# A change to a kernel

A Trainium2 kernel in raw Bass. Each change is traced through the code before it is run; then its result is given, and at the end why.

## The reference

~~~python
import numpy as np
import jax
import jax.numpy as jnp
def _softmax(x, axis=-1):
    return jax.nn.softmax(x, axis=axis)
def _gelu(x):
    return jax.nn.gelu(x, approximate=True)
def _silu(x):
    return jax.nn.silu(x)
def _sigmoid(x):
    return jax.nn.sigmoid(x)
def _layernorm(x, axis=-1, eps=1e-05):
    m = jnp.mean(x, axis=axis, keepdims=True)
    v = jnp.var(x, axis=axis, keepdims=True)
    return (x - m) / jnp.sqrt(v + eps)
def _scatter_add(tgt, idx, src, axis=0):
    return tgt.at[idx].add(src)
def _segment_sum(src, seg, n):
    return jax.ops.segment_sum(src, seg, n)
kernel_name = 'mk_flamingo_gated_d1_seqx_r4_c2dca7'
def setup_inputs(seed: int=0):
    np.random.seed(seed)
    _w = jnp.asarray
    def _rec_inputs():
        import jax
        import jax.numpy as jnp
        _rk = jax.random.key(seed)
        x = 7.22e-05 + 1 * jax.random.normal(jax.random.fold_in(_rk, 1), (32, 256, 256), jnp.float32)
        _lenS = 256 - jax.random.randint(jax.random.fold_in(_rk, 7), (32,), 0, max(1, 256 // 4) + 1, jnp.int32)
        _lenS2 = 77 - jax.random.randint(jax.random.fold_in(_rk, 8), (32,), 0, max(1, 77 // 4) + 1, jnp.int32)
        _ctx_768P = jax.random.normal(jax.random.fold_in(_rk, 11), (32, 16, 192), jnp.float32)
        _ctx_768c = jax.random.dirichlet(jax.random.fold_in(_rk, 511), 0.3 * jnp.ones((16,), jnp.float32), (32, 77))
        _ctx_768t = jnp.einsum('bsk,bkd->bsd', _ctx_768c, _ctx_768P)
        _ctx_768t = _ctx_768t * jax.lax.rsqrt(jnp.mean(jnp.square(_ctx_768t)) + 1e-12) * 0.953939
        ctx_768 = 2.09791e-05 + 1.00001 * (_ctx_768t + 0.3 * jax.random.normal(jax.random.fold_in(_rk, 611), (32, 77, 192), jnp.float32))
        _g = jax.random.normal(jax.random.fold_in(_rk, 9001), (2, 1), jnp.float32)
        _g = jnp.sign(_g) * jnp.maximum(jnp.abs(_g), 1.0) + (_g == 0) * 1.0
        g_xattn = _g[0]
        g_ffn = _g[1]
        return (x, ctx_768, g_xattn, g_ffn)
    x, ctx_768, g_xattn, g_ffn = _rec_inputs()
    def _L0_xattn_setup():
        import jax, jax.numpy as jnp
        import numpy as np
        HEADS = 8
        DIM_HEAD = 64
        SCALE = DIM_HEAD ** (-0.5)
        key = jax.random.key(seed)
        ks = jax.random.split(key, 7)
        b, n, m = (4, 512, 256)
        qd, cd, inner = (256, 192, HEADS * DIM_HEAD)
        s = lambda fan_in: 1.0 / np.sqrt(fan_in)
        return {'x': jax.random.normal(ks[0], (b, n, qd), jnp.float32), 'context': jax.random.normal(ks[1], (b, m, cd), jnp.float32), 'Wq': jax.random.normal(ks[2], (qd, inner), jnp.float32) * s(qd), 'Wk': jax.random.normal(ks[3], (cd, inner), jnp.float32) * s(cd), 'Wv': jax.random.normal(ks[4], (cd, inner), jnp.float32) * s(cd), 'Wout': jax.random.normal(ks[5], (inner, qd), jnp.float32) * s(inner), 'bout': jax.random.normal(ks[6], (qd,), jnp.float32) * 0.01}
    _L0_xattn_all = _L0_xattn_setup()
    _L0_xattn_in = {k: v for k, v in _L0_xattn_all.items() if k in ('Wq', 'Wk', 'Wv', 'Wout', 'bout')}
    del _L0_xattn_all
    def _L0_ffn_setup():
        import jax, jax.numpy as jnp
        import numpy as np
        B, S, D = (2, 256, 256)
        H = 128
        E = 16
        K = 2
        HS = 2 * H
        ROUTE_SCALE = 1.0
        def _gated_mlp_act(y):
            u, g = jnp.split(y, 2, axis=-1)
            return u * jax.nn.silu(g)
        key = jax.random.key(seed)
        ks = jax.random.split(key, 6)
        s = 0.02
        return {'x': jax.random.normal(ks[0], (B, S, D), dtype=jnp.float32), 'Wg': jax.random.normal(ks[1], (E, D), dtype=jnp.float32) * s, 'W1': jax.random.normal(ks[2], (E, D, 2 * H), dtype=jnp.float32) * s, 'W2': jax.random.normal(ks[3], (E, H, D), dtype=jnp.float32) * s, 'Ws1': jax.random.normal(ks[4], (D, 2 * HS), dtype=jnp.float32) * s, 'Ws2': jax.random.normal(ks[5], (HS, D), dtype=jnp.float32) * s}
    _L0_ffn_all = _L0_ffn_setup()
    _L0_ffn_in = {k: v for k, v in _L0_ffn_all.items() if k in ('Wg', 'W1', 'W2', 'Ws1', 'Ws2')}
    del _L0_ffn_all
    return {'x': x, 'ctx_768': ctx_768, 'g_xattn': g_xattn, 'g_ffn': g_ffn, 'L0_xattn_Wq': _L0_xattn_in['Wq'], 'L0_xattn_Wk': _L0_xattn_in['Wk'], 'L0_xattn_Wv': _L0_xattn_in['Wv'], 'L0_xattn_Wout': _L0_xattn_in['Wout'], 'L0_xattn_bout': _L0_xattn_in['bout'], 'L0_ffn_Wg': _L0_ffn_in['Wg'], 'L0_ffn_W1': _L0_ffn_in['W1'], 'L0_ffn_W2': _L0_ffn_in['W2'], 'L0_ffn_Ws1': _L0_ffn_in['Ws1'], 'L0_ffn_Ws2': _L0_ffn_in['Ws2']}
def reference(x, ctx_768, g_xattn, g_ffn, L0_xattn_Wq, L0_xattn_Wk, L0_xattn_Wv, L0_xattn_Wout, L0_xattn_bout, L0_ffn_Wg, L0_ffn_W1, L0_ffn_W2, L0_ffn_Ws1, L0_ffn_Ws2):
    import jax
    import jax.numpy as jnp
    def _L0_xattn_ref(x, context, Wq, Wk, Wv, Wout, bout):
        import jax, jax.numpy as jnp
        import numpy as np
        HEADS = 8
        DIM_HEAD = 64
        SCALE = DIM_HEAD ** (-0.5)
        b, n, _ = x.shape
        m = context.shape[1]
        q = (x @ Wq).reshape(b, n, HEADS, DIM_HEAD)
        k = (context @ Wk).reshape(b, m, HEADS, DIM_HEAD)
        v = (context @ Wv).reshape(b, m, HEADS, DIM_HEAD)
        sim = jnp.einsum('bihd,bjhd->bhij', q, k) * SCALE
        attn = jax.nn.softmax(sim, axis=-1)
        out = jnp.einsum('bhij,bjhd->bihd', attn, v).reshape(b, n, HEADS * DIM_HEAD)
        return out @ Wout + bout
    def _L0_ffn_ref(x, Wg, W1, W2, Ws1, Ws2):
        import jax, jax.numpy as jnp
        import numpy as np
        B, S, D = (2, 256, 256)
        H = 128
        E = 16
        K = 2
        HS = 2 * H
        ROUTE_SCALE = 1.0
        def _gated_mlp_act(y):
            u, g = jnp.split(y, 2, axis=-1)
            return u * jax.nn.silu(g)
        x_shape = x.shape
        xf = x.reshape(-1, D)
        scores = jax.nn.softmax(xf @ Wg.T, axis=-1)
        wk, idx = jax.lax.top_k(scores, K)
        wk = wk * ROUTE_SCALE
        cw = jnp.sum(jax.nn.one_hot(idx, E, dtype=xf.dtype) * wk[..., None], axis=1)
        h = _gated_mlp_act(jnp.einsum('td,edh->teh', xf, W1))
        z = jnp.einsum('te,teh,ehd->td', cw, h, W2)
        ys = _gated_mlp_act(xf @ Ws1) @ Ws2
        return (z + ys).reshape(x_shape)
    x = x + jnp.tanh(g_xattn[0]) * _L0_xattn_ref(_layernorm(x, axis=-1), ctx_768, L0_xattn_Wq, L0_xattn_Wk, L0_xattn_Wv, L0_xattn_Wout, L0_xattn_bout)
    x = x + jnp.tanh(g_ffn[0]) * _L0_ffn_ref(_layernorm(x, axis=-1), L0_ffn_Wg, L0_ffn_W1, L0_ffn_W2, L0_ffn_Ws1, L0_ffn_Ws2)
    return x
_drawn_inputs = setup_inputs
def setup_inputs(seed=0):
    import zlib
    import numpy as np
    out = dict(_drawn_inputs(seed))
    spreads = {}
    factors = {'L0_xattn_bout': 7.78,
     'L0_ffn_Wg': 8.0,
     'L0_ffn_W1': 8.0,
     'L0_ffn_W2': 8.0,
     'L0_ffn_Ws1': 3.845,
     'L0_ffn_Ws2': 3.829}
    for name, (base, spread) in spreads.items():
        noise = np.random.default_rng([zlib.crc32(name.encode()), seed]).standard_normal(out[name].shape)
        drawn = base * np.exp(spread * noise) if base else spread * noise
        out[name] = jnp.asarray(drawn.astype(out[name].dtype))
    for name, factor in factors.items():
        out[name] = (out[name] * factor).astype(out[name].dtype)
    return out
~~~

## The kernel

This version passes the check below. Parts that the changes do not touch are left out, as marked.

~~~python
from contextlib import ExitStack
from itertools import islice
import concourse.bass as bass
from concourse import mybir
ALU = mybir.AluOpType
ACT = mybir.ActivationFunctionType
AX = mybir.AxisListType
F32 = mybir.dt.float32
F32R = mybir.dt.float32r
BF16 = mybir.dt.bfloat16
I32 = mybir.dt.int32
P = 128
B, N, D = 32, 256, 256
# ... lines 14 to 16 left out
E, HID = 16, 128
HS = 2 * HID
T = B * N
TILES = T // P
DC = D // P
# ... lines 22 to 27 left out
SLOT_TILES = TILES + E
PAIRS = SLOT_TILES // 2
ROW = 2 * D + 4
WHALF = DC * D + D
# ... lines 32 to 34 left out
SLOT_ROWS = E // 2 * REGION
ROWS = SLOT_ROWS + P
LN_EPS = 1e-5
SCALE = DH ** -0.5
MPAR = DC * GB * HK
KP = 96
def wait(eng, sem, value):
    if not isinstance(value, int) or value > 0:
        eng.wait_ge(sem, value)
def f32(ap):
    return ap.bitcast(F32)
def products(nc, out, pairs, start=True, stop=True):
    last = None
    for n, (lh, ll, rh, rl) in enumerate(pairs):
        nc.tensor.matmul(out, lh, rh, start=start and n == 0, stop=False)
        nc.tensor.matmul(out, lh, rl, start=False, stop=False)
        last = nc.tensor.matmul(out, ll, rh, start=False, stop=stop and n == len(pairs) - 1)
    return last
# ... lines 53 to 86 left out
def attention_tensors(nc, c, ctx):
# ... lines 88 to 94 left out
    a.xT_raw = [sb(f"xT_raw{i}", [P, DC, N]) for i in range(2)]
    a.xT = [[sb(f"xT{i}_{s}", [P, DC, N], F32R) for s in ("hi", "lo")] for i in range(2)]
# ... lines 97 to 111 left out
def load_group(sp, c, a, g):
    sp.dma_start(a.ctx_raw[:, 0, :], c.ctxT[0:P, bass.ds(g * GK, GK)]).then_inc(a.ctx_in, 16)
    for first in (0, CD - P):
        sp.dma_start(a.ctx_raw[first:first + CD - P, 1, :], c.ctxT[P:CD, bass.ds(g * GK, GK)]).then_inc(a.ctx_in, 16)
def load_x_side(sp, c, a, b, par):
    sp.dma_start(a.xT_raw[par][:, :, :],
                 c.xT[:, bass.ds(b * N, N)].rearrange("(c p) n -> p c n", p=P)).then_inc(a.xT_in[par], 16)
    sp.dma_start(a.ctxb_raw[par][:, 0, :], c.ctxT[0:P, bass.ds(b * CK, CK)]).then_inc(a.ctxb_in[par], 16)
    for first in (0, CD - P):
        sp.dma_start(a.ctxb_raw[par][first:first + CD - P, 1, :], c.ctxT[P:CD, bass.ds(b * CK, CK)]
                     ).then_inc(a.ctxb_in[par], 16)
def load_x(sp, c, a, b, par):
    sp.dma_start(a.x_tok[par][:, :, :], c.x[bass.ds(b * N, N), :].rearrange("(i p) d -> p i d", p=P)
                 ).then_inc(a.x_in[par], 16)
def high(nc, out, source, done):
    nc.scalar.activation(out, source, ACT.Copy).then_inc(done, 1)
def low(nc, lo, hi, source, done):
    nc.vector.tensor_tensor(lo, source, f32(hi), ALU.subtract).then_inc(done, 1)
def high_group(nc, act, a, g):
    act.wait_ge(a.ctx_in, 48 * (g + 1))
    wait(act, a.K_done, 4 * g)
# ... lines 133 to 156 left out
def make_K(nc, pe, c, a, n, pair):
    wait(pe, a.M_lo, 4 * n)
    out, cols = a.ps_proj[1][:, 0:GK], slice(pair * P, (pair + 1) * P)
    products(nc, out, [(c.wk_hi[:, 0, cols], c.wk_lo[:, 0, cols], a.ctxM[0][:, 0, :], a.ctxM[1][:, :])], stop=False)
    stacked(nc, out, c.wk_hi[:, 1, cols], c.wk_lo[:, 1, cols], a.ctxM[0][:, 1, :]).then_inc(a.K_done, 1)
def make_M(nc, pe, c, a, n, pair, k):
    pe.wait_ge(a.K_lo, n + 1)
    wait(pe, a.M_lo, 4 * n + k - 1)
    h, cc = 2 * pair + k // 2, k % 2
    products(nc, a.ps_proj[cc][:, 0:GK], [
        (c.wq_hi[:, h, cc * P:(cc + 1) * P], c.wq_lo[:, h, cc * P:(cc + 1) * P],
         a.kT[0][:, :], a.kT[1][:, :])]).then_inc(a.M_done, 1)
def high_K(nc, act, a, n):
    act.wait_ge(a.K_done, n + 1)
    wait(act, a.M_done, 4 * n)
# ... lines 172 to 175 left out
def M_out(a, s, parity, cc, h):
    region = a.M[s][:, bass.ds(parity * MPAR + cc * GB * HK, GB * HK)]
# ... lines 178 to 187 left out
def prepare(nc, c, a):
    XB = 3
    with ExitStack() as ctx:
# ... lines 191 to 211 left out
        with nc.Block() as block:
# ... lines 213 to 239 left out
            def _(pool):
# ... lines 241 to 252 left out
                nc.gpsimd.memset(c.blank[:, 0:2 * D], 0.0).then_inc(c.blank_made, 1)
                nc.gpsimd.memset(c.blank[:, 2 * D:2 * D + 2].bitcast(I32), FAR).then_inc(c.blank_made, 1)
                nc.gpsimd.memset(c.blank[:, 2 * D + 2:], 0.0).then_inc(c.blank_made, 1)
# ... lines 256 to 335 left out
def attend(nc, c, a):
    with ExitStack() as ctx:
# ... lines 338 to 356 left out
        def M_at(s, parity, cc, q, lo, size):
            return M[s][:, bass.ds(parity * MPAR + (cc * GB + q) * HK + lo, size)]
# ... lines 359 to 368 left out
        with nc.Block() as block:
            @block.sync
            def _(sp):
                def store(b, par):
                    sp.wait_ge(x1_done, 2 * b + 2)
                    sp.dma_start(c.x1[bass.ds(b * N, N), :].rearrange("(i p) d -> p i d", p=P),
                                 x1_tok[par][:, :, :]).then_inc(x1_out[par], 16)
                def blank_rows(dram):
                    sp.dma_start(dram[SLOT_ROWS:ROWS, :], c.blank[:, :]).then_inc(c.blanked, 16)
                def body(g, first, last):
                    for q in range(GB):
# ... lines 380 to 387 left out
                        if not (last and q == GB - 1):
                            wait(sp, x1_done, 2 * b)
# ... lines 390 to 394 left out
                blank_rows(c.rows1)
# ... lines 396 to 422 left out
            def _(pe):
                def scores(b, g, q, i):
                    wait(pe, sub_done, 2 * b + i)
                    xs = xT[q % 2]
                    for half in range(2):
                        last = products(nc, ps_s[:, half, 0:HALF], [
                            (xs[0][:, k, i * P:(i + 1) * P], xs[1][:, k, i * P:(i + 1) * P],
                             M_at(0, g % 2, k, q, half * HALF, HALF), M_at(1, g % 2, k, q, half * HALF, HALF))
                            for k in range(DC)])
                    last.then_inc(score_done, 1)
                def attend_values(b):
                    pe.wait_ge(PT_lo, 4 * b + 4)
                    pe.wait_ge(V_lo, b + 1)
                    wait(pe, x1_done, 2 * b)
                    for k in range(2):
                        for pr in range(2):
                            pair = 2 * k + pr
                            last = products(nc, ps_o[k][:, pr * N:(pr + 1) * N], [
# ... lines 441 to 444 left out
                def project_out(b):
                    pe.wait_ge(OT_lo, 2 * b + 2)
                    for i in range(2):
                        products(nc, ps_o[i][:, 0:D], [
                            (OT[0][:, k, i * P:(i + 1) * P], OT[1][:, k, i * P:(i + 1) * P],
                             c.wo_hi[:, k, :], c.wo_lo[:, k, :]) for k in range(4)]).then_inc(out_done, 1)
                def make_V(b, par, m_units):
# ... lines 452 to 454 left out
                    products(nc, out, [(hi[:, 0, :], ctxb[par][1][:, :], c.wv_hi[:, 0, :], c.wv_lo[:, 0, :])],
# ... lines 456 to 458 left out
                def transpose_probs(b, i):
                    pe.wait_ge(normed, 2 * b + i + 1)
                    for j in range(2):
                        wait(pe, PT_lo, 4 * b + 2 * i + j - 1)
# ... lines 463 to 470 left out
                def body(g, first, last):
                    for q in range(GB):
# ... lines 473 to 477 left out
                        if not last:
                            wait(pe, V_lo, 0 if first and q == 0 else b)
# ... lines 480 to 509 left out
            def _(act):
                def exponentials(b, i):
                    act.wait_ge(sub_done, 2 * b + i + 1)
                    nc.scalar.activation(prob[i][:, :], prob[i][:, :], ACT.Exp,
                                         scale=c.rstd1[:, bass.ds(2 * b + i, 1)]).then_inc(exp_done, 1)
# ... lines 515 to 525 left out
                def body(g, first, last):
                    for q in range(GB):
                        b = GB * g + q
                        if not (last and q == GB - 1):
                            wait(act, score_done, 2 * b)
                            wait(act, V_done, b)
# ... lines 532 to 551 left out
            def _(v):
                S = ps_s[:, :, 0:HALF].rearrange("p a (h k) -> p a h k", h=4)
                def subtract_max(b, i):
# ... lines 555 to 558 left out
                    wait(v, PT_done, 4 * b + 2 * i - 2)
# ... lines 560 to 562 left out
                def sums(b, i):
                    v.wait_ge(exp_done, 2 * b + i + 1)
                    wait(v, normed, 2 * b + i - 1)
# ... lines 566 to 572 left out
                def residual(b, b_half, par):
                    v.wait_ge(biased, b + 1)
                    wait(v, x1_out[par], 16 * b_half)
                    for i in range(2):
# ... lines 577 to 580 left out
                        nc.vector.bn_stats(c.stats2[:, bass.ds((2 * b + i) * 6, 6)],
# ... lines 582 to 616 left out
def mix(nc, c):
    STEPS = TILES // 4
    NX = 5
    NW = 2
    K2 = CHOICES * E
    with ExitStack() as ctx:
# ... lines 623 to 625 left out
        ws1 = [sb(f"ws1_{s}", [P, DC, 2 * HS], F32R) for s in ("hi", "lo")]
        ws2 = [sb(f"ws2_{s}", [P, 2, D], F32R) for s in ("hi", "lo")]
        wg_raw, wg = sb("wg_raw", [P, DC, E]), sb("wg", [P, DC, 2 * E], F32R)
        row = [sb(f"row{i}", [P, 4, ROW]) for i in range(NX)]
        spare = row[NX - 1][:, :, :].rearrange("p i d -> p (i d)")
        ws1_raw = spare[:, 0:DC * 2 * HS].rearrange("p (k h) -> p k h", k=DC)
        ws2_raw = spare[:, DC * 2 * HS:DC * 2 * HS + 2 * D].rearrange("p (k h) -> p k h", k=2)
        yT = [[sb(f"cyT{i}_{s}", [P, DC, 512], F32R) for s in ("hi", "lo")] for i in range(2)]
# ... lines 634 to 636 left out
        after, ones = sb("after", [P, P], BF16), sb("ones", [P, P], BF16)
        keep, tile_start = sb("keep", [P, 4 * E]), sb("tile_start", [P, 1])
        start, reached, sign = sb("start", [P, K2]), sb("reached", [P, K2]), sb("sign", [P, K2])
        tokens = sb("tokens", [P, TILES], I32)
        logits, rest = sb("logits", [P, 4, E]), sb("rest", [P, 4, E])
        equal, order = sb("equal", [P, 4 * E]), sb("order", [P, 4 * E])
        top = [sb(f"top{k}", [P, 4]) for k in range(CHOICES)]
        mask = [sb(f"mask{i}", [P, 4, CHOICES, E], BF16) for i in range(2)]
        signed = [sb(f"signed{i}", [P, 4, CHOICES, E], BF16) for i in range(2)]
        gap, half, over = (sb(name, [P, 4, E + 1]) for name in ("gap", "half", "over"))
# ... lines 647 to 650 left out
        zeros, passed = sb("zeros_e", [P, E]), sb("passed", [P, K2])
# ... lines 652 to 654 left out
        ps_h = [ps(f"ps_ch{i}", [P, 512]) for i in range(3)]
        ps_o = [ps(f"ps_co{i}", [P, 2, D]) for i in range(2)]
        ps_r = ps("ps_r", [P, 512])
        ps_l = ps_r[:, 0:4 * 2 * E].rearrange("p (t e) -> p t e", t=4)
        ps_before, ps_count = ps_r[:, 256:256 + 4 * K2], ps_r[:, 384:384 + K2]
        ps_table = ps_r[0:1, 0:2 * CHOICES * SLOT_TILES]
        x1_in = [sem(f"cx_in{i}") for i in range(NX)]
        scattered = [sem(f"scattered{i}") for i in range(NX)]
# ... lines 663 to 669 left out
        g_done, u_done, silu_done, a_done = sem("g_done"), sem("u_done"), sem("csilu_done"), sem("ca_done")
        aT_hi, aT_lo, o_done, added = sem("caT_hi"), sem("caT_lo"), sem("co_done"), sem("added")
        l_done, masked, gap_ready, tanh_done = sem("l_done"), sem("masked"), sem("gap_ready"), sem("tanh_done2")
        ranked, counted, placed, chain = sem("ranked"), sem("counted"), sem("placed"), sem("chain")
        table_ready, table_rows, tails_ready = sem("table_ready"), sem("table_rows"), sem("tails_ready")
# ... lines 675 to 679 left out
        def by_choice(t):
            return t[:, :].rearrange("p (k e) -> p k e", e=E)
        def tail_of(G):
            return row[G % NX][:, :, 2 * D:]
        with nc.Block() as block:
            @block.sync
            def _(sp):
                def load_weights(e):
                    wait(sp, w_lo, e - NW + 1)
                    at, raw = raw_in[e % NW], w_raw[e % NW]
                    sp.dma_start(raw[:, 0:DC * D].rearrange("p (k h) -> p k h", k=DC),
                                 c.W1[e].rearrange("(k p) h -> p k h", p=P)).then_inc(at, 16)
                    sp.dma_start(raw[:, DC * D:WHALF], c.W2[e]).then_inc(at, 16)
                def load_rows(G):
                    u = G % NX
                    wait(sp, scattered[u], 64 * (G // NX))
# ... lines 696 to 706 left out
                sp.wait_ge(ws_lo, 2)
                load_rows(4)
                for G in range(STEPS):
                    if NX <= G + 3 < STEPS:
                        load_rows(G + 3)
                    if G + NW < STEPS:
                        load_weights(G + NW)
                sp.wait_ge(tails_ready, 1)
                blank_tails(nc, sp, nc.sync, c, c.rows1, 1, range(E // 2), c.blanked1)
            @block.gpsimd
            def _(pool):
                g = nc.gpsimd
                exact = dict(allow_small_or_imprecise_dtypes=True)
                steps = [0]
                def link(ins):
                    steps[0] += 1
# ... lines 723 to 730 left out
                for regions in (start, reached):
                    link(g.iota(regions[:, :].rearrange("p (k e o) -> p k e o", k=CHOICES, o=2),
                                [[0, CHOICES], [REGION, E // 2], [REGION - 1, 2]], base=0, channel_multiplier=0,
# ... lines 734 to 738 left out
                g.tensor_tensor(ws1[1][:, :, :], ws1_raw, f32(ws1[0][:, :, :]), ALU.subtract).then_inc(ws_lo, 1)
                pool.wait_ge(ws_hi, 2)
                g.tensor_tensor(ws2[1][:, :, :], ws2_raw, f32(ws2[0][:, :, :]), ALU.subtract).then_inc(ws_lo, 1)
                link(g.iota(tile_start[:, :], [[0, 1]], base=0, channel_multiplier=P, **exact))
                link(g.memset(zeros[:, :], 0.0))
                def note(G):
                    wait(pool, scattered[G % NX], 64 * (G // NX))
# ... lines 746 to 752 stand in the diff
                    pool.wait_ge(noted, G + 1)
                    for i in range(4):
                        if i % 2 == 0:
                            pool.wait_ge(added, 2 * G + i // 2 + 1)
                        t = 4 * G + i
                        pool.indirect_dma_start(c.rows1, bass.IndirectOffsetOnAxis(slot1[:, t:t + 1], 0),
                                                row[G % NX][:, i, :], None).then_inc(scattered[G % NX], 16)
                for G in range(STEPS + 1):
                    if G < STEPS:
# ... lines 762 to 765 left out
                for u in range(NX):
                    pool.wait_ge(scattered[u], 64 * len(range(u, STEPS, NX)))
            @block.tensor
            def _(pe):
                def transpose_y(G):
                    pe.wait_ge(y_ready, G + 1)
                    wait(pe, yT_lo, 2 * G)
                    for k in range(DC):
                        for i in range(4):
                            last = nc.tensor.transpose(ps_y[k][:, i * P:(i + 1) * P],
                                                       row[G % NX][:, i, D + k * P:D + (k + 1) * P], c.ident[:, :])
                        last.then_inc(yT_done, 1)
                def score(G):
                    pe.wait_ge(yT_lo, 2 * G + 2)
                    wait(pe, counted, G)
                    hi, lo = yT[G % 2]
                    for i in range(4):
                        token, out = slice(i * P, (i + 1) * P), ps_l[:, i, :]
                        for k in range(DC):
                            nc.tensor.matmul(out, hi[:, k, token], wg[:, k, :], start=k == 0, stop=False)
# ... lines 786 to 802 stand in the diff
                    nc.tensor.matmul(ps_before, after[:, :], m, start=True, stop=False)
                    for d in range(1, 4):
                        nc.tensor.matmul(ps_before[:, d * K2:], ones[:, :], m[:, 0:(4 - d) * K2],
                                         start=False, stop=d == 3)
                    for t in range(4):
                        last = nc.tensor.matmul(ps_count, ones[:, :], m[:, t * K2:(t + 1) * K2],
                                                start=t == 0, stop=t == 3)
                    last.then_inc(ranked, 1)
                def down(G):
                    p = G % 2
                    pe.wait_ge(aT_lo, 2 * G + 2)
                    for b in range(2):
                        wait(pe, added, 2 * (G - 1) + b + 1)
                        for i in (2 * b, 2 * b + 1):
                            last = products(nc, ps_o[b][:, i % 2, :], [
                                (aT[p][0][:, n, i * P:(i + 1) * P], aT[p][1][:, n, i * P:(i + 1) * P],
                                 ws2[0][:, n, :], ws2[1][:, n, :]) for n in range(2)])
                        last.then_inc(o_done, 1)
                transpose_y(0)
                pe.wait_ge(wg_ready, 1)
# ... lines 823 to 838 stand in the diff
                                            table[0:SLOT_TILES, column:column + 1], c.ident[0:SLOT_TILES, 0:SLOT_TILES],
                                            start=True, stop=True)
                last.then_inc(table_rows, 1)
            @block.scalar
            def _(act):
                def high_yT(G):
                    wait(act, u_done, 2 * (G - 1))
                    wait(act, l_done, G - 1)
                    for k in range(DC):
                        act.wait_ge(yT_done, 2 * G + k + 1)
                        nc.scalar.activation(yT[G % 2][0][:, k, :], ps_y[k][:, :], ACT.Copy).then_inc(yT_hi, 1)
                def silu(G, n):
                    j = 4 * G + 2 * n
                    act.wait_ge(g_done, 2 * G + n + 1)
                    wait(act, aT_lo, 2 * G + n - 1)
                    nc.scalar.activation(a[n][:, :], ps_h[j % 3][:, :], ACT.Silu).then_inc(silu_done, 1)
                def high_aT(G, n):
                    act.wait_ge(a_done, 2 * G + n + 1)
                    wait(act, o_done, 2 * (G - 1))
# ... lines 858 to 864 left out
                def normalise(G):
                    act.wait_ge(x1_in[G % NX], 16 * (G // NX + 1))
                    for i in range(4):
                        t = 4 * G + i
                        last = nc.scalar.activation(row[G % NX][:, i, D:2 * D], row[G % NX][:, i, 0:D], ACT.Identity,
# ... lines 870 to 872 left out
                nc.scalar.activation(wg[:, :, 0:E], wg_raw[:, :, :], ACT.Copy).then_inc(wg_hi, 1)
# ... lines 874 to 878 left out
                nc.scalar.activation(ws1[0][:, :, :], ws1_raw, ACT.Copy).then_inc(ws_hi, 1)
# ... lines 880 to 884 left out
                for G in range(STEPS):
                    if G + 1 < STEPS:
                        high_yT(G + 1)
                    high_weights(G)
                    halves(G)
                    silu(G, 0)
                    if G + 2 < STEPS:
                        normalise(G + 2)
                    high_aT(G, 0)
                    silu(G, 1)
                    high_aT(G, 1)
                act.wait_ge(tails_ready, 1)
                blank_tails(nc, act, nc.scalar, c, c.rows1, 1, range(E // 2, E), c.blanked1)
            @block.vector
            def _(v):
                V = nc.vector
                steps = [0]
                def link(ins):
                    steps[0] += 1
                    ins.then_inc(chain, 1)
                    v.wait_ge(chain, steps[0])
                def low_yT(G):
                    for k in range(DC):
                        v.wait_ge(yT_hi, 2 * G + k + 1)
                        V.tensor_tensor(yT[G % 2][1][:, k, :], ps_y[k][:, :], f32(yT[G % 2][0][:, k, :]),
                                        ALU.subtract).then_inc(yT_lo, 1)
                def choose(G):
                    v.wait_ge(l_done, G + 1)
                    at = ps_l
                    link(V.tensor_copy(logits[:, :, :], at[:, :, 0:E]))
                    link(V.tensor_tensor(logits[:, :, :], at[:, :, E:], logits[:, :, :], ALU.add))
                    source = logits
                    for k in range(CHOICES):
                        link(V.tensor_reduce(top[k][:, :], source[:, :, :], AX.X, ALU.max))
                        link(V.tensor_tensor(by_tile(equal), source[:, :, :], per_tile(top[k], E), ALU.is_equal))
                        link(V.tensor_tensor_scan(order[:, :], keep[:, :], equal[:, :], 0.0, ALU.mult, ALU.add))
                        chosen = V.scalar_tensor_tensor(mask[G % 2][:, :, k, :], by_tile(order), 1.0, by_tile(equal),
                                                        ALU.is_equal, ALU.mult)
                        if k == 0:
                            link(chosen)
                            link(V.scalar_tensor_tensor(rest[:, :, :], mask[G % 2][:, :, 0, :], -3e38, logits[:, :, :],
                                                        ALU.mult, ALU.add))
                            source = rest
                        else:
                            link(chosen)
                    V.tensor_tensor(signed[G % 2][:, :, :, :].rearrange("p t k e -> p t (k e)"),
                                    mask[G % 2][:, :, :, :].rearrange("p t k e -> p t (k e)"),
                                    sign[:, :].unsqueeze(1).broadcast_to((P, 4, K2)), ALU.mult).then_inc(masked, 1)
                def gaps(G):
                    V.tensor_tensor(gap[:, :, 0:E], logits[:, :, :], per_tile(top[0], E), ALU.subtract
                                    ).then_inc(gap_ready, 1)
                    V.tensor_tensor(gap[:, :, E], top[1][:, :], top[0][:, :], ALU.subtract).then_inc(gap_ready, 1)
                def weigh(G):
                    v.wait_ge(tanh_done, G + 1)
                    link(V.tensor_scalar(over[:, :, :], half[:, :, :], -1.0, 1.0, ALU.mult, ALU.add))
                    link(V.reciprocal(over[:, :, :], over[:, :, :]))
# ... lines 941 to 951 stand in the diff
                                         ALU.add))
                    V.tensor_tensor(reached[:, :], ps_count, reached[:, :], ALU.add).then_inc(counted, 1)
                    v.wait_ge(counted, G + 1)
                    link(V.tensor_tensor(spot[:, :, :], spot[:, :, :],
                                         mask[G % 2][:, :, :, :].rearrange("p t k e -> p t (k e)"), ALU.mult))
                    with nc.allow_low_precision(reason="one whole number, the other terms are zero"):
                        V.tensor_reduce(tail_of(G)[:, :, 1].bitcast(I32), spot[:, :, 0:E], AX.X, ALU.add
                                        ).then_inc(placed, 1)
                        V.tensor_reduce(slot1[:, 4 * G:4 * G + 4], spot[:, :, E:], AX.X, ALU.add
                                        ).then_inc(placed, 1)
                def low_aT(G, n):
                    v.wait_ge(aT_hi, 2 * G + n + 1)
                    V.tensor_tensor(aT[G % 2][1][:, n, :], a[n][:, :], f32(aT[G % 2][0][:, n, :]),
                                    ALU.subtract).then_inc(aT_lo, 1)
                def multiply(G, n):
                    j = 4 * G + 2 * n + 1
                    v.wait_ge(silu_done, 2 * G + n + 1)
                    v.wait_ge(u_done, 2 * G + n + 1)
                    V.tensor_tensor(a[n][:, :], ps_h[j % 3][:, :], a[n][:, :], ALU.mult).then_inc(a_done, 1)
                def add_x1(G):
                    for b in range(2):
                        v.wait_ge(o_done, 2 * G + b + 1)
                        base = row[G % NX][:, 2 * b:2 * b + 2, 0:D]
                        V.tensor_tensor(base, ps_o[b][:, :, :], base, ALU.add).then_inc(added, 1)
                def tails():
                    link(V.tensor_scalar(back[:, :], sign[:, :], (P - 1) / 2, -(P - 1) / 2, ALU.mult, ALU.add))
                    V.tensor_tensor(c.tails[:, :], reached[0:1, :], back[0:1, :], ALU.add).then_inc(tails_ready, 1)
                def tables():
# ... lines 980 to 985 left out
                    for k in range(CHOICES):
                        mine = slice(k * E, (k + 1) * E)
# ... lines 988 to 990 left out
                    link(V.tensor_scalar(table[:, 0:CHOICES], table[:, 0:CHOICES], float(E - 1), float(WROW), ALU.min,
# ... lines 992 to 1001 left out
                    V.scalar_tensor_tensor(table[:, CHOICES:], by_choice(passed)[:, :, E - 1], float(SLOT_ROWS),
                                           table[:, CHOICES:], ALU.mult, ALU.add).then_inc(table_ready, 1)
                    link(V.memset(c.weights_at[:, :], 0))
                rstd_steps(nc, v, stats, mean2[:, :], rstd2[:, :], var2[:, :], chain2, root_ready, root_done)
                V.scalar_tensor_tensor(shift2[:, :], mean2[:, :], -1.0, rstd2[:, :], ALU.mult, ALU.mult
                                       ).then_inc(ln_ready, 1)
                v.wait_ge(wg_hi, 1)
# ... lines 1009 to 1029 stand in the diff
                v.wait_ge(table_rows, 1)
                V.tensor_copy(c.weights_at[:, 2:2 + CHOICES * SLOT_TILES], ps_table[:, 0:CHOICES * SLOT_TILES])
                V.tensor_copy(c.rows_at[:, :], ps_table[:, CHOICES * SLOT_TILES:])
def blank_tails(nc, eng, queue, c, dram, choice, experts, done):
    for first in experts[::4]:
        with ExitStack() as registers:
            held = [registers.enter_context(eng.register(f"tail_{choice}_{first + i}")) for i in range(4)]
# ... lines 1037 to 1043 stand in the diff
    YROW, META_AT = D, 2 * D
    with ExitStack() as ctx:
        sb, ps, sem = allocator(nc, ctx)
        row = [sb(f"prow{i}", [P, 2, ROW]) for i in range(U)]
        yT = [[sb(f"eyT{i}_{s}", [P, DC, 2 * P], F32R) for s in ("hi", "lo")] for i in range(2)]
# ... lines 1049 to 1051 left out
        ps_y = [ps(f"ps_ey{i}", [P, DC, 2 * P]) for i in range(2)]
        ps_h = [ps(f"ps_h{i}", [P, 2, 2 * HID]) for i in range(2)]
        ps_a = [ps(f"ps_a{i}", [P, 2 * DC, P]) for i in range(2)]
        ps_z = [ps(f"ps_z{i}", [P, 2, D]) for i in range(2)]
        row_in = [sem(f"prow_in{i}") for i in range(U)]
        scattered = [sem(f"pscattered{i}") for i in range(U)]
        go = sem("send_go")
        yT_done, yT_hi, yT_lo = sem("eyT_done"), sem("eyT_hi"), sem("eyT_lo")
        h_done, silu_done, a_done = sem("h_done"), sem("silu_done"), sem("a_done")
        aT_done, aT_hi, aT_lo, z_done, final = (
            sem("aT_done"), sem("aT_hi"), sem("aT_lo"), sem("z_done"), sem("final"))
        def rounds(eng, step, first, lag=0):
# ... lines 1064 to 1073 left out
        with nc.Block() as block:
            @block.sync
            def _(sp):
                def load(dram, q):
                    u = q % U
                    wait(sp, scattered[u], 32 * (q // U))
                    with ExitStack() as registers:
# ... lines 1081 to 1083 left out
                        for i in range(2):
                            at = sp.snap(held[i], donate=True, min_val=0, max_val=ROWS - P)
                            sp.dma_start(row[u][:, i, :], dram[bass.ds(at, P), :]).then_inc(row_in[u], 16)
                sp.wait_ge(c.blanked1, 16 * E)
                for q in range(PAIRS):
                    load(c.rows1, q)
                    if q == U:
                        blank_tails(nc, sp, nc.sync, c, c.rows0, 0, range(E), c.blanked0)
                for u in range(U):
                    sp.wait_ge(scattered[u], 32 * ROUNDS)
                sp.wait_ge(c.blanked0, 16 * E)
# ... lines 1095 to 1097 left out
            def _(pool):
                def send(q, u, dram, columns, index, bound):
                    pool.wait_ge(final, q + 1)
                    pool.sem_inc(go, 1)
                    for i in range(2):
                        target = row[u][:, i, META_AT + index:META_AT + index + 1].bitcast(I32)
                        pool.indirect_dma_start(
                            dram, bass.IndirectOffsetOnAxis(target, 0), row[u][:, i, 0:columns], None,
                            bounds_check=bound, oob_is_err=False).then_inc(scattered[u], 16)
# ... lines 1107 to 1112 left out
                for u in range(U):
                    pool.wait_ge(scattered[u], 64 * ROUNDS)
            @block.tensor
            def _(pe):
                def transpose_rows(q, u, j):
                    pe.wait_ge(row_in[u], 32 * (j + 1))
                    wait(pe, yT_lo, q - 1)
                    for i in range(2):
                        for k in range(DC):
# ... lines 1122 to 1124 left out
                def split(at, first):
                    return (c.w_flat[:, bass.ds(at + first, D)], c.w_flat[:, bass.ds(at + (WHALF + first), D)])
                def hidden(q, p, at):
                    pe.wait_ge(yT_lo, q + 1)
                    wait(pe, a_done, 2 * (q - 1))
                    for i in range(2):
                        token = slice(i * P, (i + 1) * P)
                        last = products(nc, ps_h[p][:, i, :], [
                            (yT[p][0][:, k, token], yT[p][1][:, k, token], *split(at[i], k * D)) for k in range(DC)])
                    last.then_inc(h_done, 1)
                def transpose_a(q, p):
                    pe.wait_ge(a_done, 2 * q + 2)
                    wait(pe, aT_lo, q - 1)
# ... lines 1138 to 1140 left out
                def down(q, p, at):
                    pe.wait_ge(aT_lo, q + 1)
                    wait(pe, final, q - 1)
                    for i in range(2):
                        last = products(nc, ps_z[p][:, i, :], [
                            (aT[p][0][:, i, :], aT[p][1][:, i, :], *split(at[i], DC * D))])
                    last.then_inc(z_done, 1)
                def load_weights_at(known, q, u):
                    _, at = nc.values_load_multi_w_load_instructions(
                        c.weights_at[0:1, bass.ds(2 * q + 2, 4)], engines=[mybir.EngineType.PE], min_val=0,
                        max_val=(E - 1) * WROW, skip_runtime_bounds_check_because="the table is made of min(., E - 1)")
                    known[u], known[u + 1] = at[0:2], at[2:4]
                for first in (0, ROUNDS):
                    exists, known = inside(first), {}
                    def step(s, u, j):
# ... lines 1156 to 1163 left out
                        if exists(s - 1):
                            hidden(s - 1, (u - 1) % 2, known[u - 1])
                        if exists(s - 2):
                            transpose_a(s - 2, u % 2)
                        if exists(s - 3):
                            down(s - 3, (u - 3) % 2, known[u - 3])
                    rounds(pe, step, first, lag=3)
            @block.scalar
            def _(act):
                for first in (0, ROUNDS):
                    exists = inside(first)
                    def step(s, u, j):
                        if exists(s):
                            p = u % 2
                            act.wait_ge(yT_done, s + 1)
                            wait(act, h_done, s - 1)
                            nc.scalar.activation(yT[p][0][:, :, :], ps_y[p][:, :, :], ACT.Copy).then_inc(yT_hi, 1)
                        if exists(s - 1):
                            q, p = s - 1, (u - 1) % 2
                            act.wait_ge(h_done, q + 1)
                            wait(act, a_done, 2 * (q - 1))
                            nc.scalar.activation(silu[p][:, :, :], ps_h[p][:, :, HID:], ACT.Silu).then_inc(silu_done, 1)
                        if exists(s - 2):
                            q, p = s - 2, u % 2
                            act.wait_ge(aT_done, q + 1)
                            wait(act, z_done, q - 1)
# ... lines 1190 to 1192 left out
            def _(v):
                V = nc.vector
                for first, choice in ((0, 1), (ROUNDS, 0)):
                    exists = inside(first)
                    weight = META_AT + 2 + choice
                    def step(s, u, j):
                        if exists(s):
                            p = u % 2
                            v.wait_ge(yT_hi, s + 1)
                            V.tensor_tensor(yT[p][1][:, :, :], ps_y[p][:, :, :], f32(yT[p][0][:, :, :]),
                                            ALU.subtract).then_inc(yT_lo, 1)
                        if exists(s - 1):
                            q, p, b = s - 1, (u - 1) % 2, (u - 1) % U
                            v.wait_ge(silu_done, q + 1)
                            wait(v, aT_done, q - 1)
                            for i in range(2):
                                V.scalar_tensor_tensor(a[p][:, i, :], ps_h[p][:, i, 0:HID],
                                                       row[b][:, i, weight:weight + 1], silu[p][:, i, :],
                                                       ALU.mult, ALU.mult).then_inc(a_done, 1)
                        if exists(s - 2):
                            q, p = s - 2, u % 2
                            v.wait_ge(aT_hi, q + 1)
                            V.tensor_tensor(aT[p][1][:, :, :], ps_a[p][:, 0:2, :], f32(aT[p][0][:, :, :]),
                                            ALU.subtract).then_inc(aT_lo, 1)
# ... lines 1217 to 1222 left out
def flamingo(nc, x, xT, ctxT, g_xattn, g_ffn, WqT, Wk, Wv, Wout, bout, WgT, W1, W2, Ws1, Ws2, out, upto=9):
# ... lines 1224 to 1228 left out
    c.rows1 = nc.dram_tensor("rows1_scratch", (ROWS, ROW), F32, kind="Internal").ap()
    c.rows0 = nc.dram_tensor("rows0_scratch", (ROWS, ROW), F32, kind="Internal").ap()
    with ExitStack() as ctx:
# ... lines 1232 to 1235 left out
        c.blank = sb("blank", [P, ROW])
# ... lines 1237 to 1253 left out
        c.rows_at, c.tails = sb("rows_at", [1, CHOICES * SLOT_TILES], I32), sb("tails", [1, CHOICES * E], I32)
        c.blanked1, c.blanked0 = sem("blanked1"), sem("blanked0")
        c.w_flat = sb("w_flat", [P, E * WROW], F32R)
        c.w_split = c.w_flat[:, :].rearrange("p (e s w) -> p e s w", e=E, s=2)
# ... lines 1258 to 1294 left out
~~~

## The check

Each version is built for the chip and then run in the instruction-level simulator with its race detector on. The run must end, and the outputs must be finite and agree with the reference within bounds. A version can fail by a data race, a semaphore race, a deadlock, NaN or inf, wrong values, a read of memory that it has not written, or a refusal by the build. The simulator fills memory that was never written with NaN and refuses most reads of bytes that still belong to an earlier tile.

## Change 1, to the kernel above

~~~diff
--- before.py
+++ after.py
@@ -746,7 +746,7 @@
                     g.tensor_copy(tail_of(G)[:, :, 0].bitcast(I32), tokens[:, 4 * G:4 * G + 4]).then_inc(noted, 1)
                 def low_weights(e):
                     pool.wait_ge(w_hi, e + 1)
-                    pool.wait_ge(masked, e + 1)
+                    wait(pool, aT_lo, 2 * e)
                     g.tensor_tensor(c.w_split[:, e, 1, :], w_raw[e % NW][:, :], f32(c.w_split[:, e, 0, :]),
                                     ALU.subtract).then_inc(w_lo, 1)
                 def scatter(G):
@@ -786,17 +786,16 @@
                             last = nc.tensor.matmul(out[:, 0:E], lo[:, k, token], wg[:, k, 0:E], start=False,
                                                     stop=k == DC - 1)
                     last.then_inc(l_done, 1)
-                def hidden(G):
+                def hidden(G, n):
                     r = G % 2
-                    for n in range(2):
-                        for half_, first, done in ((0, HS + n * P, g_done), (1, n * P, u_done)):
-                            j = 4 * G + 2 * n + half_
-                            if j >= 3:
-                                taken = silu_done if (j - 3) % 2 == 0 else a_done
-                                pe.wait_ge(taken, (j - 3) // 2 + 1)
-                            products(nc, ps_h[j % 3][:, :], [
-                                (ws1[0][:, k, first:first + P], ws1[1][:, k, first:first + P],
-                                 yT[r][0][:, k, :], yT[r][1][:, k, :]) for k in range(DC)]).then_inc(done, 1)
+                    for half_, first, done in ((0, HS + n * P, g_done), (1, n * P, u_done)):
+                        j = 4 * G + 2 * n + half_
+                        if j >= 3:
+                            taken = silu_done if (j - 3) % 2 == 0 else a_done
+                            pe.wait_ge(taken, (j - 3) // 2 + 1)
+                        products(nc, ps_h[j % 3][:, :], [
+                            (ws1[0][:, k, first:first + P], ws1[1][:, k, first:first + P],
+                             yT[r][0][:, k, :], yT[r][1][:, k, :]) for k in range(DC)]).then_inc(done, 1)
                 def rank(G):
                     pe.wait_ge(masked, G + 1)
                     m = signed[G % 2][:, :, :, :].rearrange("p t k e -> p (t k e)")
@@ -823,16 +822,17 @@
                 score(0)
                 pe.wait_ge(ws_lo, 2)
                 pe.wait_ge(consts, 9)
-                for G in range(STEPS + 1):
+                for G in range(STEPS):
                     if G + 1 < STEPS:
                         transpose_y(G + 1)
+                    hidden(G, 0)
+                    rank(G)
                     if G >= 1:
                         down(G - 1)
-                    if G < STEPS:
-                        rank(G)
-                        hidden(G)
                     if G + 1 < STEPS:
                         score(G + 1)
+                    hidden(G, 1)
+                down(STEPS - 1)
                 pe.wait_ge(table_ready, 1)
                 for n, column in enumerate((1, 0, 3, 2)):
                     last = nc.tensor.matmul(ps_table[:, n * SLOT_TILES:(n + 1) * SLOT_TILES],
@@ -941,11 +941,11 @@
                     link(V.scalar_tensor_tensor(over[:, :, :], half[:, :, :], 1.0, over[:, :, :], ALU.add, ALU.mult))
                     link(V.tensor_reduce(total[:, :], over[:, :, 0:E], AX.X, ALU.add))
                     link(V.reciprocal(total[:, :], total[:, :]))
-                    wait(v, scattered[G % NX], 64 * (G // NX))
                     tail = tail_of(G)
                     link(V.tensor_scalar(tail[:, :, 2], total[:, :], c.tanh_g[:, 1:2], None, ALU.mult))
                     V.tensor_tensor(tail[:, :, 3], over[:, :, E], tail[:, :, 2], ALU.mult)
                 def place(G):
+                    wait(v, scattered[G % NX], 64 * (G // NX))
                     v.wait_ge(ranked, G + 1)
                     before = ps_before.rearrange("p (t x) -> p t x", t=4)
                     link(V.tensor_tensor(spot[:, :, :], before, reached[:, :].unsqueeze(1).broadcast_to((P, 4, K2)),
@@ -1009,21 +1009,28 @@
                 V.tensor_tensor(wg[:, :, E:], wg_raw[:, :, :], f32(wg[:, :, 0:E]), ALU.subtract).then_inc(wg_ready, 1)
                 v.wait_ge(consts, 9)
                 low_yT(0)
+                choose(0)
+                gaps(0)
                 for G in range(STEPS):
-                    choose(G)
-                    gaps(G)
+                    if G >= 1:
+                        multiply(G - 1, 1)
+                        low_aT(G - 1, 0)
+                        low_aT(G - 1, 1)
+                    if G + 1 < STEPS:
+                        low_yT(G + 1)
+                    multiply(G, 0)
+                    place(G)
+                    if G == STEPS - 1:
+                        tails()
+                    weigh(G)
                     if G >= 1:
                         add_x1(G - 1)
                     if G + 1 < STEPS:
-                        low_yT(G + 1)
-                    multiply(G, 0)
-                    weigh(G)
-                    place(G)
-                    if G == STEPS - 1:
-                        tails()
-                    multiply(G, 1)
-                    low_aT(G, 0)
-                    low_aT(G, 1)
+                        choose(G + 1)
+                        gaps(G + 1)
+                multiply(STEPS - 1, 1)
+                low_aT(STEPS - 1, 0)
+                low_aT(STEPS - 1, 1)
                 v.wait_ge(consts, 11)
                 tables()
                 add_x1(STEPS - 1)
@@ -1037,7 +1044,7 @@
             eng.load(held, c.tails[0:1, choice * E + first:choice * E + first + 4])
             for register in held:
                 at = eng.snap(register, donate=True, min_val=0, max_val=SLOT_ROWS - P)
-                queue.dma_start(dram[bass.ds(at, P), :], c.blank[:, :]).then_inc(done, 16)
+                queue.dma_start(dram[bass.ds(at, P), D:], c.blank[:, D:]).then_inc(done, 16)
 def passes(nc, c):
     U = 10
     ROUNDS = PAIRS // U
~~~

### Trace

1. The hunks, in order.
 - `low_weights(e)`: the wait on `masked` at `e + 1` becomes a wait on `aT_lo` at `2 * e`. It reads `w_raw` and writes `c.w_split`.
 - `hidden(G)` becomes `hidden(G, n)`, with the same `ps_h[j % 3]` and the same waits.
 - PE loop: the order is now `transpose_y(G+1)`, `hidden(G,0)`, `rank(G)`, `down(G-1)`, `score(G+1)`, `hidden(G,1)`, with `down(15)` after the loop.
 - The wait on `scattered` moves from `weigh` to `place`.
 - Vector loop: `choose(0)` and `gaps(0)` come before the loop. `place` runs before `weigh`. `multiply(G-1,1)` and both `low_aT(G-1,·)` move to the next trip.
 - `blank_tails`: the DMA covers columns `D:` (260 of 516) instead of the whole row, in `rows1` and `rows0`.

2. `low_weights`. TILES is 64 and STEPS is 16. At e=0 there is no wait. At e=7 it waits for `aT_lo` 14, which `low_aT(6,1)` gives at the start of vector trip 7. At e=15 it waits for 30. The data it reads is still guarded by `w_hi`. `load_weights(e)` needs `w_lo` at `e - 1`, so weights for G=7 need pool item 5, which needs `aT_lo` 10. That is given at the start of vector trip 5, so no cycle is visible. Lines 762 to 765 (pool order) are left out.

3. `ps_h` reuse across three banks. For G=1, n=0: j=4 waits for `a_done` 1, from `multiply(0,0)` in vector trip 0. j=5 waits for `silu_done` 2, from `silu(0,1)`. For n=1: j=6 waits for `a_done` 2, from `multiply(0,1)` at the start of vector trip 1. j=7 waits for `silu_done` 3, from `silu(1,0)`. Each wait names the reader of product j-3, and each provider comes earlier in its queue.

4. Can the new PE and vector orders deadlock? Trip 0: PE `rank(0)` needs `masked` 1, given by `choose(0)` before the loop. `score(1)` needs `yT_lo` 4 and `counted` 1. Vector trip 0 gives `low_yT(1)`, then `multiply(0,0)` (needs `u_done` 1, `silu_done` 1), then `place(0)`. All follow from `transpose_y(1)`, `hidden(0,0)` and `rank(0)`, which precede `score(1)`. `choose(1)` needs `l_done` 2 from `score(1)`. Trip 7: `down(6)` needs `aT_lo` 14, at the start of vector trip 7. That needs `high_aT(6,1)`, thus `a_done` 14 from `multiply(6,1)`, thus `u_done` 14 from the end of PE trip 6. `add_x1(6)` needs `o_done` 14 from that `down(6)`. Last trip: `down(15)` needs `aT_lo` 32, given by the calls after the vector loop, before `tables()` and `add_x1(15)`. The chain is acyclic.

5. Is `yT[G % 2]` kept for the late `hidden(G,1)`? The next writer of that slot is `high_yT(G+2)`, which waits for `u_done` at `2 * (G + 1)`. That increment belongs to `hidden(G,1)` itself. The low half follows through `yT_hi`. `ps_y` is rewritten only after `wait(pe, yT_lo, 2 * G)`.

6. Bank `ps_r` holds logits, `ps_before` and `ps_count`. `rank(G)` writes after `masked` G+1, which follows every read in `choose(G)`. `score(G+1)` waits for `counted` G+1, incremented by the operation reading `ps_count`; the `ps_before` read was linked before it. No collision remains here.

7. `a` and `aT`. `silu(G,0)` waits for `aT_lo` at `2G - 1`, which is `low_aT(G-1,0)`. `silu(G,1)` waits for `2G`. `high_aT(G,·)` waits for `o_done` at `2(G-1)`, so `down(G-2)` has finished with that parity. `signed[(G+1)%2]` was read by `rank(G-1)`, and `place(G-1)` waited for `ranked` G.

8. Does the scatter send tail columns 2 and 3 before `weigh` writes them? `placed` now comes before `weigh(G)`. But `scatter(G)` also has `pool.wait_ge(added, 2 * G + i // 2 + 1)` for i=0 and i=2. `add_x1(G)` is issued a trip after `weigh(G)`, with linked operations between them that wait for completion. For G=15, linked operations in `tables()` lie between. The Trainium skill's VectorE queue is strict FIFO, and the `link` waits supply completion. The `scattered` wait in `place` precedes every tail write of the Vector engine, `weigh` included.

9. `half`, `gap`, `over`: `gaps(G+1)` follows `weigh(G)`, which waited for `tanh_done` G+1, so the activation has read `gap`. `tails()` reads `reached` after `v.wait_ge(counted, G + 1)`; moving it before `weigh` changes no input of it.

10. `blank_tails`. Operand shapes match: [128, 260] on both sides, a legal DRAM and SBUF copy. Who writes columns 0:256 of the padding rows now? `rows1` is `kind="Internal"`. Its writers are `blank_rows` (`SLOT_ROWS:ROWS` only), the scatters of real tokens to their own slots, and `blank_tails`. Before the change, `blank_tails` was what gave padding rows their first 256 columns. `c.blank[:, 0:2 * D]` is zero, but only its half from D on is copied now.

11. Are those rows read? `passes` executes `sp.dma_start(row[u][:, i, :], dram[bass.ds(at, P), :])`, 128 full rows of 516 columns. An expert's token count is rarely a multiple of 128, so its last tile holds padding rows. 32 expert-and-choice counts cannot plausibly all be multiples of 128. The table lines are partly left out, but SLOT_TILES = TILES + E = 80 exists precisely for partial tiles. The load therefore reads columns 0:256 that nothing wrote.

12. Would that corrupt results? Columns D:2D feed the transpose, and those are blanked, so NaN does not enter a contraction over tokens. Columns 0:D are presumably the base of the final addition (lines 1217 to 1222 are left out). Rows with index `FAR` are dropped through `bounds_check=bound, oob_is_err=False`. Numerically the output would remain right. The check is stricter, however: never-written bytes are NaN there, and such a read is itself a failure. `rows0` has the same hole.

13. Weighing. The reordered loops close through `added`, `counted`, `u_done` and `aT_lo`. The narrowed blanking leaves an unwritten half in padding rows that the full-row loads of `passes` read on every schedule. The forecast is a read of never-written DRAM at an early partial tile. The main doubt is whether the simulator objects to a value that is carried and then dropped; if it reports only the later sum, the same hole appears as NaN.

Verdict before the run: it reads memory that it has not written, or goes out of bounds (chance of passing: 36 in 100).

### Result

The version produced NaN or inf.

~~~text
NonfiniteError: rows1_scratch has 31488 nan elements, 47.674418604651166%
~~~

## Trying a fix

Steps 10 to 12 found it. The percentage puts 31488 NaN in 66048 elements, which is 128 rows of 516 columns: one load of `passes` from `rows1_scratch`. And 31488 is 123 rows times the 256 columns before `D:` that `blank_tails` no longer writes. The loads need whole rows, so the repair must blank whole rows.

~~~diff
--- before.py
+++ after.py
@@ -1045,5 +1045,5 @@
             for register in held:
                 at = eng.snap(register, donate=True, min_val=0, max_val=SLOT_ROWS - P)
-                queue.dma_start(dram[bass.ds(at, P), D:], c.blank[:, D:]).then_inc(done, 16)
+                queue.dma_start(dram[bass.ds(at, P), :], c.blank[:, :]).then_inc(done, 16)
 def passes(nc, c):
     U = 10
~~~

Both scratch tensors go through this helper, so whole-row blanking gives every padding row its first 256 columns before `passes` loads it, with unchanged semaphore counts. The reordered loops of `mix` stay. Their waits close by steps 2 to 9, and the failing load comes after `mix`, so a deadlock there is unlikely. What remains is a fault hidden behind the NaN: a wrong value from the moved `weigh` or `tails`, or a race in a later pass. That weighs little. Chance of passing: 90 in 100.

The patched version passed the check.

The run confirms that whole-row blanking cures the fault in `rows1`, the tensor that the message names, and that no such fault stops the run in `rows0`, with the reordered loops of `mix` kept; the patched version was not run on a chip. It gives up the narrowed blanking, one hunk of the change, and adds no wait. No run tested the other hunks one by one. That `mix` ends before the failing load, as the forecast has it, rests partly on left-out lines. No other printed place needs mending.

## Why change 1 failed

The deciding rule comes from the check: never-written memory holds NaN, and the result shows that a plain float32 DMA load from DRAM which picks it up is refused, even where the value might later be dropped. Before the change, the whole-row copy from `c.blank` protected the full-width loads of padding rows.

On a chip those columns would hold leftover data. The printed `send` and the printed `c.blank` contents suggest such rows are dropped through `FAR` and `oob_is_err=False`, but the transposed columns and final addition in `passes` and the value of `FAR` are left out, so harm is not settled. Not run.

The trace in hindsight. The forecast was right about the cause, though the result words it as NaN rather than as a read of unwritten memory. Steps 10 and 11 decided it, by listing the writers of columns 0:256 and then the full-row reader. The result settles the doubt in step 13: the check objects to the loaded value itself, before any later sum. Step 12 rested on left-out lines for "presumably the base of the final addition" and "the output would remain right"; no run tested either. Step 2 left the pool order open, and the patched version passes with the reordered loops kept. The hole in `rows0` would likely have been met later; the restored line closes both.

To carry over. When a change narrows the columns of an initialising DMA on scratch DRAM, list every later read of those rows with its full width, including values that are only carried along and later dropped.
